# A change to a kernel

A Trainium2 kernel in Tile for eight cores. Each change is traced through the code before it is run; then its result is given, and at the end why.

## The inputs

From the reference program:

~~~python
kernel_name = 'mk_flamingo_gated_d2_seqx_r8_2fed6c'
~~~

The reference program's inputs, by name, type and shape, before any split over the cores:

~~~text
x: bfloat16 [8, 128, 256]
ctx_2048: bfloat16 [8, 128, 256]
g_xattn: bfloat16 [2]
g_ffn: bfloat16 [2]
L0_xattn_ssm_kernel: bfloat16 [16, 256]
L0_xattn_D: bfloat16 [16]
L0_ffn_w_gate: bfloat16 [256, 8]
L0_ffn_w_gate_up: bfloat16 [8, 256, 256]
L0_ffn_w_down: bfloat16 [8, 128, 256]
L0_ffn_w_sh_gate_up: bfloat16 [256, 1024]
L0_ffn_w_sh_down: bfloat16 [512, 256]
L1_ffn_w_router: bfloat16 [256, 32]
L1_ffn_corr_bias: bfloat16 [32]
L1_ffn_gate_w: bfloat16 [32, 256, 176]
L1_ffn_up_w: bfloat16 [32, 256, 176]
L1_ffn_down_w: bfloat16 [32, 176, 256]
L1_ffn_sh_gate_w: bfloat16 [256, 352]
L1_ffn_sh_up_w: bfloat16 [256, 352]
L1_ffn_sh_down_w: bfloat16 [352, 256]
~~~

## The kernel

This version passes the check below. Lines that stand in the diff are not repeated here, as marked.

~~~python
import concourse.bass as bass
import concourse.tile as tile
from concourse import mybir
from concourse.masks import make_identity
BF = mybir.dt.bfloat16
HF = mybir.dt.float16
F32 = mybir.dt.float32
F32R = mybir.dt.float32r
ALU = mybir.AluOpType
ACTF = mybir.ActivationFunctionType
AX = mybir.AxisListType
def input_shard_spec():
    b = ("core_a", "core_b", "hbm")
    return {"x": (b, None, None), "ctx_2048": (b, None, None)}
def bc(ap, axis, n):
    ap = ap.unsqueeze(axis)
    shape = list(ap.shape)
    shape[axis] = n
    return ap.to_broadcast(shape)
def kernel(tc, ins, outs):
    nc = tc.nc
    V, S, G, PE = nc.vector, nc.scalar, nc.gpsimd, nc.tensor
# ... lines 23 to 29 stand in the diff
            return PS.tile([128, n], dt, name=name, tag="b")
        def warm(lhsT, rhs, n):
# ... lines 32 to 56 stand in the diff
        nc.sync.dma_start(out=gates[:, 0:2], in_=ins["g_xattn"][:].unsqueeze(0).to_broadcast([128, 2]))
        nc.sync.dma_start(out=gates[:, 2:4], in_=ins["g_ffn"][:].unsqueeze(0).to_broadcast([128, 2]))
        d_sb = A.tile([128, 1], BF, name="d_sb")
        da = D[:]
        nc.sync.dma_start(out=d_sb[:], in_=bass.AP(da.tensor, 0, [[1, 16], [0, 8], [1, 1]]))
        nc.sync.dma_start(out=Ff[:, 0:127], in_=bass.AP(scr[:].tensor, 1, [[1, 128], [1, 127]]))
        idb = A.tile([128, 128], BF, name="idb")
        G.memset(idb[:], 0.0)
        G.affine_select(out=idb[:], in_=idb[:], pattern=[[-1, 128]], compare_op=ALU.not_equal, fill=1.0, base=0, channel_multiplier=1)
        tri = A.tile([128, 128], BF, name="tri")
        G.memset(tri[:], 1.0)
        G.affine_select(out=tri[:], in_=tri[:], pattern=[[1, 128]], compare_op=ALU.is_ge, fill=0.0, base=-127, channel_multiplier=1)
        wg0 = W.tile([128, 2, 8], BF, name="wg0")
        nc.sync.dma_start(out=wg0[:], in_=ins["L0_ffn_w_gate"][:, :].rearrange("(p k) e -> p k e", k=2))
        sgu0 = W.tile([128, 2, 1024], BF, name="sgu0")
        nc.sync.dma_start(out=sgu0[:], in_=ins["L0_ffn_w_sh_gate_up"][:, :].rearrange("(p k) f -> p k f", k=2))
        gu0 = W.tile([128, 8, 2, 256], BF, name="gu0")
        nc.sync.dma_start(out=gu0[:].rearrange("p e k f -> p e (k f)"), in_=ins["L0_ffn_w_gate_up"][:, :, :].rearrange("e (p k) f -> p e (k f)", k=2))
        sd0 = W.tile([128, 4, 256], BF, name="sd0")
        nc.sync.dma_start(out=sd0[:], in_=ins["L0_ffn_w_sh_down"][:, :].rearrange("(b p) h -> p b h", p=128))
        wd0 = W.tile([128, 8, 256], BF, name="wd0")
        nc.sync.dma_start(out=wd0[:], in_=ins["L0_ffn_w_down"][:, :, :].rearrange("e p h -> p e h"))
        wr1 = W.tile([128, 2, 32], BF, name="wr1")
        nc.sync.dma_start(out=wr1[:], in_=ins["L1_ffn_w_router"][:, :].rearrange("(p k) e -> p k e", k=2))
        cb1 = W.tile([128, 32], BF, name="cb1")
        nc.sync.dma_start(out=cb1[:], in_=ins["L1_ffn_corr_bias"][:].unsqueeze(0).to_broadcast([128, 32]))
        sg1 = W.tile([128, 2, 352], BF, name="sg1")
# ... lines 84 to 93 stand in the diff
            g_t = W.tile([128, 8, 2, 176], BF, name=f"gw{c}")
            nc.sync.dma_start(out=g_t[:].rearrange("p e k m -> p e (k m)"),
                              in_=ins["L1_ffn_gate_w"][8 * c:8 * c + 8, :, :].rearrange("e (p k) m -> p e (k m)", k=2))
            u_t = W.tile([128, 8, 2, 176], BF, name=f"uw{c}")
# ... lines 98 to 121 stand in the diff
                S.activation(out=dummy[:], in_=eps[:], func=table)
            V.reciprocal(mv[:, 1:2], sd[:])
            return mv
        crev = A.tile([128, 2, 128], BF, name="crev")
        pst = list(ctx_sb[:].ap[0])
        for lb in range(2):
            V.tensor_copy(crev[:, lb, :], bass.AP(ctx_sb[:].tensor, ctx_sb[:].offset + lb * 128 + 127, [pst, [-1, 128]]))
        cps = bank(BF, "cps")
        for lb in range(2):
# ... lines 131 to 144 stand in the diff
            sl = Ft[:, 4 * pp:4 * pp + 4, 0:128]
            V.tensor_tensor(out=sl, in0=sl, in1=bc(tri[:], 1, 4), op=ALU.mult)
        qr = {}
        def qrep(pp):
            rp = bank(F32, "rp")
            for ph in range(2):
                PE.matmul(rp[:, ph * 256:ph * 256 + 256], lhsT=Rp[:, pp * 2 + ph, :], rhs=q0[:], start=True, stop=True)
            qr[pp] = A.tile([128, 512], F32, name=f"qr{pp}")
            S.copy(out=qr[pp][:], in_=rp[:])
        ys = {}
        def ymm(pp):
            y = ys[pp] = bank(F32, "y")
            for ph in range(2):
                p = pp * 2 + ph
                for h2 in range(2):
                    h = 2 * p + h2
                    rows = slice(64 * h2, 64 * h2 + 64)
                    PE.matmul(y[rows, ph * 256:ph * 256 + 256], lhsT=kv[:, 0, h, :, :].rearrange("p i j -> p (i j)"), rhs=Ft[:, h, :], start=True, stop=False)
                    PE.matmul(y[rows, ph * 256 + 128:ph * 256 + 256], lhsT=kv[:, 1, h, :, :].rearrange("p i j -> p (i j)"), rhs=Ft[:, h, 0:128], start=False, stop=True)
        order = [1, 2, 3, 0]
        yqs = {}
        def yqmul(pp):
            yqs[pp] = R.tile([128, 512], F32R, name="yq", tag="yq")
            V.tensor_tensor(out=yqs[pp][:], in0=ys[pp][:], in1=qr[pp][:], op=ALU.mult)
        def ored(pp):
            for ph in range(2):
# ... lines 171 to 226 stand in the diff
        mq = A.tile([128, 128], HF, name="mq")
        G.memset(mq[:], 0.0)
        G.affine_select(out=mq[:], in_=mq[:], pattern=[[-1, 128]], compare_op=ALU.is_ge, fill=-40000.0, base=0, channel_multiplier=1)
        mk = A.tile([128, 128], HF, name="mk")
        G.memset(mk[:], 0.0)
# ... lines 232 to 239 stand in the diff
            xv = xn[:].rearrange("p (a k) -> p k a", k=2)
            for k in range(2):
                PE.transpose(tp[:, k * 128:(k + 1) * 128], xv[:, k, :], idh[:])
            xT = A.tile([128, 2, 128], HF, name=nm)
            V.tensor_copy(xT[:].rearrange("p a b -> p (a b)"), tp[:, 0:256])
            return xT
        xT = ln_T(x1, "xT0", ACTF.Silu)
        lg = bank(F32, "lg")
        for k in range(2):
            PE.matmul(lg[:, 0:8], lhsT=xT[:, k, :], rhs=wg0[:, k, :], start=(k == 0), stop=(k == 1))
        def proj(dst, wsel):
            for b in range(4):
# ... lines 252 to 315 stand in the diff
        for g in range(4):
            sq = bank(F32, "sq")
            PE.matmul(sq[:], lhsT=idh[:], rhs=bc(mq[:], 1, 4), start=True, stop=False)
            sqs.append(sq)
        mv = ln_stats(x2[:], ACTF.Exp)
        qn = A.tile([128, 256], BF, name="qn")
        V.tensor_scalar(out=qn[:], in0=x2[:], scalar1=mv[:, 0:1], scalar2=mv[:, 1:2], op0=ALU.subtract, op1=ALU.mult)
        qps = bank(BF, "qps")
        for lb in range(2):
            PE.transpose(qps[:, lb * 128:(lb + 1) * 128], qn[:, lb * 128:(lb + 1) * 128], idb[:])
        qT = A.tile([128, 2, 128], BF, name="qT")
        V.tensor_copy(qT[:].rearrange("p a b -> p (a b)"), qps[:, 0:256])
        nm = A.tile([128, 16], BF, name="nm")
        for g in range(4):
            lb = g // 2
            PE.matmul(sqs[g][:], lhsT=qT[:, lb, :], rhs=kbd[:, lb, (g % 2) * 4:(g % 2) * 4 + 4, :], start=False, stop=True)
        sks = {}
        def scores(g):
            lb = g // 2
            sk = sks[g] = bank(F32, "sk")
            PE.matmul(sk[:], lhsT=idh[:], rhs=bc(mk[:], 1, 4), start=True, stop=False, skip_group_check=True)
            for hh in range(4):
                PE.matmul(sk[:, hh * 128:(hh + 1) * 128], lhsT=kbd[:, lb, (4 * g + hh) % 8, :], rhs=qT[:, lb, :], start=False, stop=False, skip_group_check=True)
        def negmax(g):
            with nc.allow_low_precision("the row maximum may be rounded to bf16"):
                V.tensor_reduce(out=nm[:, 4 * g:4 * g + 4], in_=sqs[g][:].rearrange("p (a b) -> p a b", a=4), axis=AX.X, op=ALU.max, negate=True)
        mpss = {}
        def mtr(lb):
            mpss[lb] = bank(BF, "mps")
            PE.transpose(mpss[lb][0:8, 0:128], nm[:, 8 * lb:8 * lb + 8], idb[:])
        def mev(lb):
            V.tensor_copy(mT[0:8, lb, :], mpss[lb][0:8, 0:128])
        pTs = {}
        def expo(g):
            lb = g // 2
            for hh in range(4):
                hr = (4 * g + hh) % 8
                PE.matmul(sks[g][:, hh * 128:(hh + 1) * 128], lhsT=idb[:, hr:hr + 1].to_broadcast([128, 128]), rhs=mT[:, lb, :], start=False, stop=True, skip_group_check=True)
            pTs[g] = R.tile([128, 4, 128], BF, name="pT", tag="pT")
            S.activation(out=pTs[g][:].rearrange("p a b -> p (a b)"), in_=sks[g][:], func=ACTF.Exp, scale=0.25)
# ... lines 356 to 446 stand in the diff
        pa = A.tile([128, 8, 2], F32, name="pa")
        ga = A.tile([128, 8], F32, name="ga")
        gb = A.tile([128, 8], F32, name="gb")
        g8 = A.tile([128, 8], F32, name="g8")
# ... lines 451 to 457 stand in the diff
        s4 = sf[:].rearrange("p (g a b) -> p g a b", g=8, a=2)
        V.tensor_tensor(out=pm[:], in0=s4[:, :, :, 0], in1=s4[:, :, :, 1], op=ALU.max)
        V.tensor_tensor(out=pa[:], in0=s4[:, :, :, 0], in1=s4[:, :, :, 1], op=ALU.add)
        gu(-1)
        silu(-1)
        gu(0)
        silu(0)
        V.tensor_tensor(out=ga[:], in0=pm[:, :, 0], in1=pm[:, :, 1], op=ALU.add)
        V.tensor_tensor(out=gb[:], in0=pa[:, :, 0], in1=pa[:, :, 1], op=ALU.max)
        V.tensor_tensor(out=ga[:], in0=ga[:], in1=gb[:], op=ALU.max)
        V.max(out=g8[:], in_=ga[:])
        prod(-1)
        V.tensor_scalar(out=pen[:], in0=ga[:], scalar1=g8[:, 3:4], scalar2=-1e30, op0=ALU.is_lt, op1=ALU.mult)
        V.tensor_tensor(out=mk_[:].rearrange("p (g a) -> p g a", g=8), in0=sf[:].rearrange("p (g a) -> p g a", g=8), in1=bc(pen[:], 2, 4), op=ALU.add)
# ... lines 472 to 505 stand in the diff
        with tc.collective(replica_groups=[list(range(8))], shared_outs=[every[:]], sems=1) as cc:
            (recv,) = cc.sems
            cc.remote_dma_broadcast_einops(every[:], y[:], remote_sem=recv, repeat="R p f -> S p R f")
            cc.wait_inc(recv, 16, acquire=[every[:]])
        nc.sync.dma_start(out=out[:, :, :].rearrange("r p f -> p r f"), in_=every[:])
~~~

## The check

Each version is built for the chip and then run in the instruction-level simulator with its race detector on. The run must end, and the outputs must be finite and agree with the reference within bounds. A version can fail by a data race, a semaphore race, a deadlock, NaN or inf, wrong values, a read of memory that it has not written, or a refusal by the build. The simulator fills memory that was never written with NaN and refuses most reads of bytes that still belong to an earlier tile. Tile gives a tile its slot at its first write; tiles of one tag take their slots in the order in which the code first writes them, while other ready work may be reordered; a deadlock over slots is found when the kernel is built.

## Change 1, to the kernel above

~~~diff
--- before.py
+++ after.py
@@ -23,7 +23,7 @@
     out = outs[0]
     x, ctx = ins["x"], ins["ctx_2048"]
     ker, D = ins["L0_xattn_ssm_kernel"], ins["L0_xattn_D"]
-    with tc.sbuf_pool(name="w", bufs=1) as W, tc.sbuf_pool(name="a", bufs=1) as A, tc.sbuf_pool(name="r", bufs=3) as R, \
+    with tc.sbuf_pool(name="w", bufs=1) as W, tc.sbuf_pool(name="a", bufs=1) as A, tc.sbuf_pool(name="r", bufs=3) as R, tc.sbuf_pool(name="p4", bufs=5) as P4, \
             tc.psum_pool(name="ps", bufs=8) as PS, tc.tile_pool(name="dr", bufs=1, space=bass.MemoryType.DRAM) as DR, tc.manual_schedule():
         def bank(dt=F32, name="bank"):
             n = 512 if dt in (F32, F32R) else 1024
@@ -32,25 +32,25 @@
             junk = bank(F32, "junk")
             for _ in range(n):
                 PE.matmul(junk[:, 0:rhs.free_size()], lhsT=lhsT, rhs=rhs, start=True, stop=True)
+        z = A.tile([1, 128], BF, name="z")
+        V.memset(z[:], 0.0)
         ctx_sb = A.tile([128, 256], BF, name="ctx_sb")
         nc.sync.dma_start(out=ctx_sb[:], in_=ctx[0])
+        kr = ker[:, :]
+        scr = DR.tile([1, 256], BF, name="scr")
         x_sb = A.tile([128, 256], BF, name="x_sb")
         nc.scalar.dma_start(out=x_sb[:], in_=x[0])
-        z = A.tile([1, 128], BF, name="z")
-        V.memset(z[:], 0.0)
+        nc.scalar.dma_start(out=scr[:, 128:256], in_=kr[0:1, 0:128])
+        nc.scalar.dma_start(out=scr[:, 0:128], in_=z[:])
         wz = A.tile([128, 512], BF, name="wz")
         V.memset(wz[:], 0.0)
         eps = A.tile([128, 1], F32, name="eps")
         V.memset(eps[:], 1e-5)
         dummy = A.tile([128, 1], F32, name="dummy")
         S.activation(out=dummy[:], in_=eps[:], func=ACTF.Sqrt)
-        kr = ker[:, :]
         Ft = A.tile([128, 16, 256], BF, name="Ft")
         Ff = Ft[:].rearrange("p h c -> p (h c)")
         nc.sync.dma_start(out=Ff[:, 1024:2560], in_=bass.AP(kr.tensor, 1024 - 127, [[1, 128], [1, 1536]]))
-        scr = DR.tile([1, 256], BF, name="scr")
-        nc.scalar.dma_start(out=scr[:, 128:256], in_=kr[0:1, 0:128])
-        nc.scalar.dma_start(out=scr[:, 0:128], in_=z[:])
         nc.scalar.dma_start(out=Ff[:, 127:1024], in_=bass.AP(kr.tensor, 0, [[1, 128], [1, 897]]))
         nc.sync.dma_start(out=Ff[:, 2560:4096], in_=bass.AP(kr.tensor, 2560 - 127, [[1, 128], [1, 1536]]))
         gates = A.tile([128, 4], BF, name="gates")
@@ -84,10 +84,8 @@
         su1 = W.tile([128, 2, 352], BF, name="su1")
         nc.sync.dma_start(out=sg1[:], in_=ins["L1_ffn_sh_gate_w"][:, :].rearrange("(p k) f -> p k f", k=2))
         nc.sync.dma_start(out=su1[:], in_=ins["L1_ffn_sh_up_w"][:, :].rearrange("(p k) f -> p k f", k=2))
-        sd1 = W.tile([128, 3, 256], BF, name="sd1")
-        shd = ins["L1_ffn_sh_down_w"]
-        nc.sync.dma_start(out=sd1[:, 0:2, :], in_=shd[0:256, :].rearrange("(b p) h -> p b h", p=128))
-        nc.sync.dma_start(out=sd1[0:96, 2, :], in_=shd[256:352, :])
+        sd1 = W.tile([128, 4, 256], BF, name="sd1")
+        nc.sync.dma_start(out=sd1[0:88, :, :], in_=ins["L1_ffn_sh_down_w"][:, :].rearrange("(p j) h -> p j h", j=4))
         gw, uw, dw = [], [], []
         dflat = ins["L1_ffn_down_w"][:, :, :].rearrange("e m h -> (e m) h")
         for c in range(4):
@@ -98,24 +96,32 @@
             nc.sync.dma_start(out=u_t[:].rearrange("p e k m -> p e (k m)"),
                               in_=ins["L1_ffn_up_w"][8 * c:8 * c + 8, :, :].rearrange("e (p k) m -> p e (k m)", k=2))
             d_t = W.tile([128, 11, 256], BF, name=f"dw{c}")
-            nc.sync.dma_start(out=d_t[:], in_=dflat[1408 * c:1408 * c + 1408, :].rearrange("(b p) h -> p b h", p=128))
+            nc.sync.dma_start(out=d_t[:], in_=dflat[1408 * c:1408 * c + 1408, :].rearrange("(p j) h -> p j h", j=11))
             gw.append(g_t); uw.append(u_t); dw.append(d_t)
-        warm(wz[:, 0:128], wz[:], 6)
-        sel = A.tile([128, 8, 144], F32R, name="sel")
-        V.memset(sel[:].bitcast(F32), 0.0)
-        selF = sel[:].rearrange("p a b -> p (a b)")
+        warm(wz[:, 0:128], wz[:], 5)
         idh = A.tile([128, 128], HF, name="idh")
         V.tensor_copy(idh[:], idb[:])
+        sel = A.tile([128, 8, 144], F32R, name="sel")
+        selF = sel[:].rearrange("p a b -> p (a b)")
+        G.memset(sel[:].bitcast(F32), 0.0)
         s0 = A.tile([128, 16], F32, name="s0")
         V.tensor_reduce(out=s0[:].rearrange("q (h j) -> q h j", h=2), in_=idb[:].rearrange("q (h i j) -> q h j i", h=2, i=8), axis=AX.X, op=ALU.add)
         Rp = A.tile([128, 8, 128], F32R, name="Rp")
         Rp3 = Rp[:].rearrange("q p (r j) -> q (p r) j", j=8)
+        V.tensor_copy(Rp3[:, 0:64, :], bc(idb[:, 0:64], 2, 8))
         G.tensor_copy(Rp3[:, 64:128, :], bc(idb[:, 64:128], 2, 8))
-        def ln_stats(src, table):
-            st = R.tile([128, 6], F32, name="st", tag="st")
-            V.bn_stats(out=st[:], in_=src)
+        hs = A.tile([128, 16], F32, name="hs")
+        V.tensor_reduce(out=hs[:], in_=idb[:].rearrange("q (h i) -> q h i", h=16), axis=AX.X, op=ALU.add)
+        hmf = A.tile([128, 8], F32, name="hmf")
+        V.tensor_reduce(out=hmf[:], in_=idb[:].rearrange("q (p r) -> q p r", p=8), axis=AX.X, op=ALU.add)
+        hmb = A.tile([128, 8], BF, name="hmb")
+        def ln_stats(src, table, stats=None):
+            if stats is None:
+                st = R.tile([128, 6], F32, name="st", tag="st")
+                V.bn_stats(out=st[:], in_=src)
+                stats = st[:]
             mv = R.tile([128, 2], F32, name="mv", tag="mv")
-            V.bn_aggr(out=mv[:], in_=st[:])
+            V.bn_aggr(out=mv[:], in_=stats)
             sd = R.tile([128, 1], F32, name="sd", tag="sd")
             S.activation(out=sd[:], in_=mv[:, 1:2], func=ACTF.Sqrt, bias=eps[:, 0:1])
             if table is not None:
@@ -131,14 +137,17 @@
             PE.transpose(cps[:, 256 + lb * 128:256 + (lb + 1) * 128], crev[:, lb, :], idb[:])
         cTr = A.tile([128, 2, 128], BF, name="cTr")
         S.copy(out=cTr[:].rearrange("p a b -> p (a b)"), in_=cps[:, 256:512])
-        V.tensor_copy(Rp3[:, 0:64, :], bc(idb[:, 0:64], 2, 8))
-        mv = ln_stats(x_sb[:], None)
+        st = A.tile([128, 6], F32, name="st0")
+        V.bn_stats(out=st[:], in_=x_sb[:])
+        mv = A.tile([128, 2], F32, name="mv0")
+        V.bn_aggr(out=mv[:], in_=st[:])
+        sd = A.tile([128, 1], F32, name="sd_0")
+        S.activation(out=sd[:], in_=mv[:, 1:2], func=ACTF.Sqrt, bias=eps[:, 0:1])
+        warm(wz[:, 0:128], wz[:], 2)
         q0 = A.tile([128, 256], F32R, name="q0")
-        V.tensor_scalar(out=q0[:], in0=x_sb[:], scalar1=mv[:, 0:1], scalar2=mv[:, 1:2], op0=ALU.subtract, op1=ALU.mult)
-        warm(wz[:, 0:128], wz[:], 3)
         kv = A.tile([128, 2, 16, 8, 8], HF, name="kv")
-        def kvmul(eng, hh):
-            for lb in range(2):
+        def kvmul(eng, hh, lbs=(0, 1)):
+            for lb in lbs:
                 cc = cTr[:, lb, :].rearrange("p (h i) -> p h i", h=16)[:, hh:hh + 4, :]
                 eng.tensor_tensor(out=kv[:, lb, hh:hh + 4, :, :], in0=bc(cc, 3, 8), in1=bc(cc, 2, 8), op=ALU.mult)
         def trimul(pp):
@@ -171,56 +180,57 @@
                 p = pp * 2 + ph
                 PE.matmul(o0[:, 0:256], lhsT=selF[:, p * 128:(p + 1) * 128], rhs=yqs[pp][:, ph * 256:ph * 256 + 256],
                           start=(pp == order[0] and ph == 0), stop=(pp == order[-1] and ph == 1))
+        kvmul(V, 4, (0,))
+        V.reciprocal(mv[:, 1:2], sd[:])
+        kvmul(G, 8)
+        V.tensor_scalar(out=q0[:], in0=x_sb[:], scalar1=mv[:, 0:1], scalar2=mv[:, 1:2], op0=ALU.subtract, op1=ALU.mult)
         qrep(1)
         qrep(2)
-        kvmul(V, 4)
-        kvmul(G, 8)
+        kvmul(V, 4, (1,))
         trimul(1)
         ymm(1)
-        V.tensor_copy(sel[:, :, 0:16], bc(s0[:], 1, 8))
-        qrep(3)
         kvmul(V, 12)
         trimul(2)
         ymm(2)
+        qrep(3)
         qrep(0)
-        o0 = bank(F32, "o0")
+        V.tensor_copy(sel[:, :, 0:16], bc(s0[:], 1, 8))
         yqmul(1)
         kvmul(G, 0)
         kq = A.tile([128, 256], F32R, name="kq")
         G.tensor_tensor(out=kq[:], in0=q0[:].bitcast(F32), in1=ctx_sb[:], op=ALU.mult)
-        hs = A.tile([128, 16], F32, name="hs")
-        V.tensor_reduce(out=hs[:], in_=idb[:].rearrange("q (h i) -> q h i", h=16), axis=AX.X, op=ALU.add)
         bd = A.tile([128, 128], F32R, name="bd")
         G.tensor_scalar(out=bd[:].rearrange("p (h i) -> p h i", h=16), in0=bc(hs[:], 2, 8), scalar1=d_sb[:, 0:1], scalar2=None, op0=ALU.mult)
+        G.tensor_copy(hmb[:], hmf[:])
+        cT = A.tile([128, 2, 128], BF, name="cT")
+        cps2 = bank(BF, "cps2")
+        for lb in range(2):
+            PE.transpose(cps2[:, lb * 128:(lb + 1) * 128], ctx_sb[:, lb * 128:(lb + 1) * 128], idb[:])
+        S.copy(out=cT[:].rearrange("p a b -> p (a b)"), in_=cps2[:, 0:256])
         tg = A.tile([128, 4], F32, name="tg")
         S.activation(out=tg[:], in_=gates[:], func=ACTF.Tanh)
+        S.activation(out=dummy[:], in_=eps[:], func=ACTF.Sqrt)
         trimul(3)
         ymm(3)
+        yqmul(2)
+        o0 = bank(F32, "o0")
         ored(1)
-        yqmul(2)
         trimul(0)
         ymm(0)
         ored(2)
         dps = bank(F32, "dps")
         PE.matmul(dps[:, 0:256], lhsT=bd[:], rhs=kq[:], start=True, stop=True)
-        cT = A.tile([128, 2, 128], BF, name="cT")
-        cps2 = bank(BF, "cps2")
-        for lb in range(2):
-            PE.transpose(cps2[:, lb * 128:(lb + 1) * 128], ctx_sb[:, lb * 128:(lb + 1) * 128], idb[:])
-        S.copy(out=cT[:].rearrange("p a b -> p (a b)"), in_=cps2[:, 0:256])
         yqmul(3)
         ored(3)
+        yqmul(0)
+        ored(0)
         t1 = A.tile([128, 256], F32, name="t1")
         V.tensor_tensor(out=t1[:], in0=dps[:, 0:256], in1=ctx_sb[:], op=ALU.mult)
-        yqmul(0)
-        ored(0)
         xd = A.tile([128, 256], F32, name="xd")
         V.scalar_tensor_tensor(out=xd[:], in0=t1[:], scalar=tg[:, 0:1], in1=x_sb[:], op0=ALU.mult, op1=ALU.add)
-        warm(selF[:, 0:128], yqs[0][:], 6)
+        warm(selF[:, 0:128], yqs[0][:], 5)
         x1 = A.tile([128, 256], F32, name="x1")
         V.scalar_tensor_tensor(out=x1[:], in0=o0[:, 0:256], scalar=tg[:, 0:1], in1=xd[:], op0=ALU.mult, op1=ALU.add)
-        hmb = A.tile([128, 8], BF, name="hmb")
-        hmf = A.tile([128, 8], F32, name="hmf")
         vaug = A.tile([128, 16, 17], BF, name="vaug")
         G.memset(vaug[:, :, 16:17], 1.0)
         G.tensor_copy(vaug[:, :, 0:16], ctx_sb[:].rearrange("p (h d) -> p h d", h=16))
@@ -232,8 +242,11 @@
         G.affine_select(out=mk[:], in_=mk[:], pattern=[[1, 128]], compare_op=ALU.is_ge, fill=-40000.0, base=0, channel_multiplier=-1)
         mT = A.tile([128, 2, 128], BF, name="mT")
         G.memset(mT[:], 0.0)
-        def ln_T(src, nm, table):
-            mv = ln_stats(src[:], table)
+        kbd = A.tile([128, 2, 8, 128], BF, name="kbd")
+        for lb in range(2):
+            G.tensor_tensor(out=kbd[:, lb, :, :], in0=bc(cT[:, lb, :], 1, 8), in1=bc(hmb[:], 2, 128), op=ALU.mult)
+        def ln_T(src, nm, table, stats=None):
+            mv = ln_stats(src[:], table, stats)
             xn = R.tile([128, 256], HF, name="xn", tag="xn")
             V.tensor_scalar(out=xn[:], in0=src[:], scalar1=mv[:, 0:1], scalar2=mv[:, 1:2], op0=ALU.subtract, op1=ALU.mult)
             tp = bank(HF, "tp")
@@ -252,64 +265,83 @@
                 for k in range(2):
                     PE.matmul(dst[:, b * 128:(b + 1) * 128], lhsT=wsel(b, k), rhs=xT[:, k, :], start=(k == 0), stop=(k == 1))
         gps, ups, sls = [], [], []
-        for unit in range(3):
-            gp, up = bank(F32, "gp"), bank(F32, "up")
-            if unit == 0:
-                proj(gp, lambda b, k: sgu0[:, k, b * 128:(b + 1) * 128])
-                proj(up, lambda b, k: sgu0[:, k, 512 + b * 128:512 + (b + 1) * 128])
-            else:
-                e0 = (unit - 1) * 4
-                proj(gp, lambda b, k: gu0[:, e0 + b, k, 0:128])
-                proj(up, lambda b, k: gu0[:, e0 + b, k, 128:256])
-            gps.append(gp); ups.append(up)
-        lgs = A.tile([128, 8], F32, name="lgs")
-        V.tensor_copy(lgs[:], lg[:, 0:8])
-        m8 = A.tile([128, 8], F32, name="m8")
-        V.max(out=m8[:], in_=lgs[:])
-        df = A.tile([128, 1], F32, name="df")
-        V.tensor_tensor(out=df[:], in0=m8[:, 0:1], in1=m8[:, 1:2], op=ALU.subtract)
-        th = A.tile([128, 1], F32, name="th")
-        S.activation(out=th[:], in_=df[:], func=ACTF.Tanh, scale=0.5)
-        for unit in range(3):
+        def gate(unit):
+            gp = bank(F32, "gp")
+            e0 = (unit - 1) * 4
+            proj(gp, (lambda b, k: sgu0[:, k, b * 128:(b + 1) * 128]) if unit == 0 else (lambda b, k: gu0[:, e0 + b, k, 0:128]))
+            gps.append(gp)
+        def up(unit):
+            up_ = bank(F32, "up")
+            e0 = (unit - 1) * 4
+            proj(up_, (lambda b, k: sgu0[:, k, 512 + b * 128:512 + (b + 1) * 128]) if unit == 0 else (lambda b, k: gu0[:, e0 + b, k, 128:256]))
+            ups.append(up_)
+        def silu0(unit):
             sl_ = R.tile([128, 512], HF, name="sl", tag="sl")
             S.activation(out=sl_[:], in_=gps[unit][:], func=ACTF.Silu)
             sls.append(sl_)
-        w2 = A.tile([128, 1], F32, name="w2")
-        V.tensor_scalar(out=w2[:], in0=th[:], scalar1=-0.5, scalar2=0.5, op0=ALU.mult, op1=ALU.add)
-        c0a = A.tile([128, 8], F32, name="c0a")
-        V.tensor_scalar(out=c0a[:], in0=lgs[:], scalar1=m8[:, 0:1], scalar2=th[:], op0=ALU.is_equal, op1=ALU.mult)
-        c0b = A.tile([128, 8], F32, name="c0b")
-        V.tensor_scalar(out=c0b[:], in0=lgs[:], scalar1=m8[:, 1:2], scalar2=w2[:], op0=ALU.is_ge, op1=ALU.mult)
-        c0 = A.tile([128, 8], HF, name="c0")
-        V.tensor_tensor(out=c0[:], in0=c0a[:], in1=c0b[:], op=ALU.add)
-        cp = bank(HF, "cp")
-        PE.transpose(cp[0:8, 0:128], c0[:], idh[:])
         acts = [R.tile([128, 4, 128], BF, name="act", tag="act") for _ in range(3)]
         def actmul(unit):
             V.tensor_tensor(out=acts[unit][:].rearrange("p a b -> p (a b)"), in0=sls[unit][:], in1=ups[unit][:], op=ALU.mult)
-        actmul(0)
-        c0T = A.tile([8, 128], HF, name="c0T")
-        V.tensor_copy(c0T[:], cp[0:8, 0:128])
-        for unit in (1, 2):
+        f0 = None
+        def down0(unit):
+            for b in range(4):
+                w = sd0[:, b, :] if unit == 0 else wd0[:, (unit - 1) * 4 + b, :]
+                PE.matmul(f0[:, 0:256], lhsT=acts[unit][:, b, :], rhs=w, start=(unit == 0 and b == 0), stop=(unit == 2 and b == 3))
+        cbs = {}
+        def comb(unit):
             cbp = bank(F32, "cbp")
             for b in range(4):
                 e = (unit - 1) * 4 + b
                 PE.matmul(cbp[:, b * 128:(b + 1) * 128], lhsT=idh[0:8, e:e + 1].to_broadcast([8, 128]), rhs=c0T[:], start=True, stop=True)
-            V.tensor_tensor(out=sls[unit][:], in0=sls[unit][:], in1=cbp[:], op=ALU.mult)
-            actmul(unit)
+            cbs[unit] = R.tile([128, 512], HF, name="cbs", tag="cbs")
+            S.copy(out=cbs[unit][:], in_=cbp[:])
+        def slmul(unit):
+            V.tensor_tensor(out=sls[unit][:], in0=sls[unit][:], in1=cbs[unit][:], op=ALU.mult)
+        lgs = A.tile([128, 8], F32, name="lgs")
+        m8 = A.tile([128, 8], F32, name="m8")
+        df = A.tile([128, 1], F32, name="df")
+        th = A.tile([128, 1], F32, name="th")
+        w2 = A.tile([128, 1], F32, name="w2")
+        c0a = A.tile([128, 8], F32, name="c0a")
+        c0b = A.tile([128, 8], F32, name="c0b")
+        c0 = A.tile([128, 8], HF, name="c0")
+        c0T = A.tile([8, 128], HF, name="c0T")
+        gate(0)
+        V.tensor_copy(lgs[:], lg[:, 0:8])
+        V.max(out=m8[:], in_=lgs[:])
+        V.tensor_tensor(out=df[:], in0=m8[:, 0:1], in1=m8[:, 1:2], op=ALU.subtract)
+        S.activation(out=th[:], in_=df[:], func=ACTF.Tanh, scale=0.5)
+        silu0(0)
+        up(0)
+        gate(1)
+        silu0(1)
+        V.tensor_scalar(out=w2[:], in0=th[:], scalar1=-0.5, scalar2=0.5, op0=ALU.mult, op1=ALU.add)
+        V.tensor_scalar(out=c0a[:], in0=lgs[:], scalar1=m8[:, 0:1], scalar2=th[:], op0=ALU.is_equal, op1=ALU.mult)
+        V.tensor_scalar(out=c0b[:], in0=lgs[:], scalar1=m8[:, 1:2], scalar2=w2[:], op0=ALU.is_ge, op1=ALU.mult)
+        V.tensor_tensor(out=c0[:], in0=c0a[:], in1=c0b[:], op=ALU.add)
+        cp = bank(HF, "cp")
+        PE.transpose(cp[0:8, 0:128], c0[:], idh[:])
+        up(1)
+        gate(2)
+        V.tensor_copy(c0T[:], cp[0:8, 0:128])
+        actmul(0)
+        comb(1)
+        silu0(2)
+        up(2)
+        comb(2)
+        S.activation(out=dummy[:], in_=eps[:], func=ACTF.Sqrt)
+        slmul(1)
+        actmul(1)
+        slmul(2)
+        actmul(2)
         f0 = bank(F32, "f0")
-        for unit in range(3):
-            for b in range(4):
-                w = sd0[:, b, :] if unit == 0 else wd0[:, (unit - 1) * 4 + b, :]
-                PE.matmul(f0[:, 0:256], lhsT=acts[unit][:, b, :], rhs=w, start=(unit == 0 and b == 0), stop=(unit == 2 and b == 3))
+        down0(0)
+        warm(wz[:, 0:128], wz[:], 2)
+        down0(1)
+        warm(wz[:, 0:128], wz[:], 1)
+        down0(2)
         x2 = A.tile([128, 256], F32, name="x2")
         V.scalar_tensor_tensor(out=x2[:], in0=f0[:, 0:256], scalar=tg[:, 2:3], in1=x1[:], op0=ALU.mult, op1=ALU.add)
-        with nc.allow_low_precision("0/1 mask"):
-            V.tensor_reduce(out=hmf[:], in_=idb[:].rearrange("q (p r) -> q p r", p=8), axis=AX.X, op=ALU.add)
-        G.tensor_copy(hmb[:], hmf[:])
-        kbd = A.tile([128, 2, 8, 128], BF, name="kbd")
-        for lb in range(2):
-            G.tensor_tensor(out=kbd[:, lb, :, :], in0=bc(cT[:, lb, :], 1, 8), in1=bc(hmb[:], 2, 128), op=ALU.mult)
         af = acts[2][:].rearrange("p a b -> p (a b)")
         warm(af[:, 0:128], af, 4)
         sqs = []
@@ -356,91 +388,93 @@
         def pvmm(g):
             for hh in range(4):
                 h = 4 * g + hh
-                PE.matmul(pv[:, h * 17:(h + 1) * 17], lhsT=pTs[g][:, hh, :], rhs=vaug[:, h, :], start=True, stop=True)
+                PE.matmul(pvs[g // 2][:, (h % 8) * 17:(h % 8 + 1) * 17], lhsT=pTs[g][:, hh, :], rhs=vaug[:, h, :], start=True, stop=True)
+        x3 = A.tile([128, 256], F32, name="x3")
+        rs = A.tile([128, 16], F32, name="rs")
+        st3 = A.tile([128, 2, 6], F32, name="st3")
+        def fin(half):
+            pv3 = pvs[half][:, 0:136].rearrange("p (h d) -> p h d", h=8)
+            c = slice(128 * half, 128 * half + 128)
+            r_ = rs[:, 8 * half:8 * half + 8]
+            V.reciprocal(r_, pv3[:, :, 16])
+            V.tensor_tensor(out=x3[:, c].rearrange("p (h d) -> p h d", h=8), in0=pv3[:, :, 0:16], in1=bc(r_, 2, 16), op=ALU.mult)
+            V.scalar_tensor_tensor(out=x3[:, c], in0=x3[:, c], scalar=tg[:, 1:2], in1=x2[:, c], op0=ALU.mult, op1=ALU.add)
+            V.bn_stats(out=st3[:, half, :], in_=x3[:, c])
+        pvs = {}
         negmax(0)
         negmax(1)
         scores(0)
         scores(1)
         mtr(0)
+        mev(0)
         negmax(2)
-        mev(0)
         negmax(3)
         expo(0)
         expo(1)
         scores(2)
         scores(3)
-        pv = bank(F32, "pv")
-        pvmm(0)
+        pvs[0] = bank(F32, "pv")
         mtr(1)
         mev(1)
+        pvmm(0)
+        pvmm(1)
         expo(2)
         expo(3)
-        pvmm(1)
+        fin(0)
+        pvs[1] = bank(F32, "pv")
         pvmm(2)
         pvmm(3)
+        S.activation(out=dummy[:], in_=eps[:], func=ACTF.Sqrt)
         pf = pTs[3][:].rearrange("p a b -> p (a b)")
         warm(pf[:, 0:128], pf, 8)
-        pv3 = pv[:, 0:272].rearrange("p (h d) -> p h d", h=16)
-        rs = A.tile([128, 16], F32, name="rs")
-        V.reciprocal(rs[:], pv3[:, :, 16])
-        x3 = A.tile([128, 256], F32, name="x3")
-        V.tensor_tensor(out=x3[:].rearrange("p (h d) -> p h d", h=16), in0=pv3[:, :, 0:16], in1=bc(rs[:], 2, 16), op=ALU.mult)
-        V.scalar_tensor_tensor(out=x3[:], in0=x3[:], scalar=tg[:, 1:2], in1=x2[:], op0=ALU.mult, op1=ALU.add)
-        yT = ln_T(x3, "xT1", ACTF.Silu)
+        fin(1)
+        yT = ln_T(x3, "xT1", ACTF.Silu, st3[:])
         rl = bank(F32, "rl")
         for k in range(2):
             PE.matmul(rl[:, 0:32], lhsT=yT[:, k, :], rhs=wr1[:, k, :], start=(k == 0), stop=(k == 1))
-        act = A.tile([128, 47 * 128], BF, name="act1")
-        SH0 = 44 * 128
-        pend = {}
-        def gu(pr):
-            gp, up = bank(F32, "gp"), bank(F32, "up")
-            for t, w, ws in ((gp, gw, sg1), (up, uw, su1)):
-                for k in range(2):
-                    rhs = ws[:, k, :] if pr < 0 else w[pr // 4][:, (pr % 4) * 2:(pr % 4) * 2 + 2, k, :]
-                    PE.matmul(t[:, 0:352], lhsT=yT[:, k, :], rhs=rhs, start=(k == 0), stop=(k == 1))
-            pend[pr] = (gp, up)
-        def silu(pr):
-            gp, up = pend[pr]
-            s_ = R.tile([128, 352], BF, name="s1", tag="s1")
-            S.activation(out=s_[:], in_=gp[:, 0:352], func=ACTF.Silu)
-            pend[pr] = (s_, up)
-        def prod(pr):
-            s_, up = pend[pr]
-            c = SH0 if pr < 0 else pr * 352
-            V.tensor_tensor(out=act[:, c:c + 352], in0=s_[:], in1=up[:, 0:352], op=ALU.mult)
-        def route(pr):
-            for i in range(2):
-                e = 2 * pr + i
-                aa = act[:, e * 176:(e + 1) * 176]
-                V.tensor_scalar(out=aa, in0=aa, scalar1=cmb[:, e:e + 1], scalar2=None, op0=ALU.mult)
-        def prodroute(pr):
-            s_, up = pend[pr]
-            for i in range(2):
-                e = 2 * pr + i
-                V.scalar_tensor_tensor(out=act[:, e * 176:(e + 1) * 176], in0=up[:, i * 176:(i + 1) * 176], scalar=cmb[:, e:e + 1],
-                                       in1=s_[:, i * 176:(i + 1) * 176], op0=ALU.mult, op1=ALU.mult)
-        blocks = [(b, 128, sd1[:, b - 44, :]) for b in (44, 45)] + [(46, 96, sd1[0:96, 2, :])] + [(b, 128, dw[b // 11][:, b % 11, :]) for b in range(44)]
-        nd = [0]
-        groups = []
-        fo = None
-        def tgroup(n):
-            blks = blocks[nd[0]:nd[0] + n]
-            nd[0] += n
-            tp = bank(BF, "atp")
-            for i, (b, w_, _) in enumerate(blks):
-                PE.transpose(tp[0:w_, i * 128:(i + 1) * 128], act[:, b * 128:b * 128 + w_], idb[:])
-            aT = R.tile([128, 4, 128], BF, name="aT", tag="aT")
-            if all(w_ == 128 for _, w_, _ in blks):
-                V.tensor_copy(aT[:, 0:n, :].rearrange("p a b -> p (a b)"), tp[:, 0:n * 128])
-            else:
-                for i, (_, w_, _) in enumerate(blks):
-                    V.tensor_copy(aT[0:w_, i, :], tp[0:w_, i * 128:(i + 1) * 128])
-            groups.append((blks, aT))
-        def dgroup():
-            blks, aT = groups.pop(0)
-            for i, (b, w_, w) in enumerate(blks):
-                PE.matmul(fo[:, 0:256], lhsT=aT[0:w_, i, :], rhs=w, start=(b == 44), stop=(b == 43))
+        blocks = [(c, j) for c in range(4) for j in range(11)]
+        units = [blocks[4 * n:4 * n + 4] for n in range(11)]
+        pend, prods, fin_ = {}, {}, {}
+        def wsel(t, c, j, k):
+            w = t[c][:, :, k, :].rearrange("p e (m j) -> p e m j", j=11)
+            return w[:, :, :, j]
+        def gu(n):
+            gp, up_ = bank(F32, "gp"), bank(F32, "up")
+            for t, w, ws in ((gp, gw, sg1), (up_, uw, su1)):
+                for i in range(4):
+                    for k in range(2):
+                        if n < 0:
+                            lhsT, rows = ws[:, k, :].rearrange("p (m j) -> p m j", j=4)[:, :, i], 88
+                        else:
+                            lhsT, rows = wsel(w, *units[n][i], k), 128
+                        PE.matmul(t[0:rows, i * 128:(i + 1) * 128], lhsT=lhsT, rhs=yT[:, k, :], start=(k == 0), stop=(k == 1))
+            pend[n] = (gp, up_)
+        def silu(n):
+            gp, up_ = pend[n]
+            rows = 88 if n < 0 else 128
+            s_ = R.tile([128, 512], BF, name="s1", tag="s1")
+            S.activation(out=s_[0:rows, :], in_=gp[0:rows, :], func=ACTF.Silu)
+            pend[n] = (s_, up_)
+        def prod(n):
+            s_, up_ = pend[n]
+            rows = 88 if n < 0 else 128
+            prods[n] = P4.tile([128, 4, 128], BF, name="prod", tag="prod")
+            V.tensor_tensor(out=prods[n][0:rows].rearrange("p a b -> p (a b)"), in0=s_[0:rows, :], in1=up_[0:rows, :], op=ALU.mult)
+        def route(n):
+            i = 0
+            while i < 4:
+                c, j0 = units[n][i]
+                m = sum(1 for (cc, _) in units[n] if cc == c)
+                V.tensor_tensor(out=prods[n][:, i:i + m, :], in0=prods[n][:, i:i + m, :], in1=bc(cbS[:, c, :], 1, m), op=ALU.mult)
+                i += m
+        def down(n):
+            for i in range(4):
+                if n < 0:
+                    lhsT, w = prods[n][0:88, i, :], sd1[0:88, i, :]
+                else:
+                    c, j = units[n][i]
+                    lhsT, w = prods[n][:, i, :], dw[c][:, j, :]
+                PE.matmul(fo[:, 0:256], lhsT=lhsT, rhs=w, start=(n < 0 and i == 0), stop=(n == 10 and i == 3))
         sc = A.tile([128, 32], F32, name="sc")
         sf = A.tile([128, 32], F32, name="sf")
         pm = A.tile([128, 8, 2], F32, name="pm")
@@ -451,7 +485,9 @@
         pen = A.tile([128, 8], F32, name="pen")
         mk_ = A.tile([128, 32], F32, name="msk")
         e8 = A.tile([128, 8], F32, name="e8")
-        cmb = A.tile([128, 32], F32, name="cmb")
+        cmb = A.tile([128, 32], HF, name="cmb")
+        cmT = A.tile([32, 128], HF, name="cmT")
+        cbS = A.tile([128, 4, 128], HF, name="cbS")
         S.activation(out=sc[:], in_=rl[:, 0:32], func=ACTF.Tanh, scale=0.5)
         V.tensor_scalar(out=sc[:], in0=sc[:], scalar1=0.5, scalar2=0.5, op0=ALU.mult, op1=ALU.add)
         V.tensor_tensor(out=sf[:], in0=sc[:], in1=cb1[:], op=ALU.add)
@@ -472,34 +508,33 @@
         gu(1)
         silu(1)
         V.max(out=e8[:], in_=mk_[:])
+        V.scalar_tensor_tensor(out=cmb[:], in0=mk_[:], scalar=e8[:, 5:6], in1=sc[:], op0=ALU.is_ge, op1=ALU.mult)
         prod(0)
-        V.scalar_tensor_tensor(out=cmb[:], in0=mk_[:], scalar=e8[:, 5:6], in1=sc[:], op0=ALU.is_ge, op1=ALU.mult)
         fo = bank(F32, "fo")
-        tgroup(3)
+        down(-1)
+        cmp = bank(HF, "cmp")
+        PE.transpose(cmp[0:32, 0:128], cmb[:], idh[:])
+        S.copy(out=cmT[:], in_=cmp[0:32, 0:128])
+        gu(2)
+        cbp = bank(F32, "cbp1")
+        for c in range(4):
+            PE.matmul(cbp[:, c * 128:(c + 1) * 128], lhsT=bc(idh[0:32, 8 * c:8 * c + 8], 2, 16), rhs=cmT[:], start=True, stop=True)
+        S.copy(out=cbS[:].rearrange("p a b -> p (a b)"), in_=cbp[:])
+        prod(1)
         route(0)
-        gu(2)
         silu(2)
-        dgroup()
-        prodroute(1)
-        for pr in range(3, 16):
-            gu(pr)
-            silu(pr)
-            ready = 3 + (pr - 1) * 352 // 128
-            while ready - nd[0] >= 4:
-                tgroup(4)
-            prodroute(pr - 1)
-            while len(groups) > 1:
-                dgroup()
-        tgroup(4)
-        prodroute(15)
-        while groups:
-            dgroup()
-        while nd[0] < 47:
-            tgroup(min(4, 47 - nd[0]))
-            if len(groups) > 1:
-                dgroup()
-        while groups:
-            dgroup()
+        route(1)
+        for n in range(3, 11):
+            gu(n)
+            silu(n)
+            prod(n - 1)
+            route(n - 1)
+            down(n - 3)
+        prod(10)
+        route(10)
+        down(8)
+        down(9)
+        down(10)
         y = A.tile([128, 256], BF, name="yout")
         V.scalar_tensor_tensor(out=y[:], in0=fo[:, 0:256], scalar=tg[:, 3:4], in1=x3[:], op0=ALU.mult, op1=ALU.add)
         every = A.tile([128, 8, 256], BF, name="every")
~~~

### Trace

1. The diff, hunk by hunk.
 - New pool `P4` (5 buffers).
 - `z`, `scr` and its two fills move up the queues.
 - `sd1` becomes `[128,4,256]`, row map `(p j)`; `dw` gets row map `(p j)`, j=11.
 - `sel` is zeroed on G; all Rp copies come early; `hs`, `hmf`, `hmb` move up; `ln_stats` takes `stats`.
 - The first norm is inlined; `kvmul` takes `lbs`.
 - The attention order is reshuffled; `cT`, `kbd` move up.
 - Layer 0 FFN is interleaved, with `cbs` copies.
 - `pv` is split into two banks, with `fin` and `st3`.
 - Layer 1 FFN is computed hidden-major: no `act1`, `tgroup` or `aT`; new `prods`, `cmT`, `cbS`.

2. `scr`. Are its bytes written before `Ff[:, 0:127]` reads them? `scr[:, 128:256]` comes from `ker`, `scr[:, 0:128]` from `z`, and `V.memset(z[:], 0.0)` precedes. The read covers flat elements 1 to 254. Both fills are issued earlier in code and the read names the same DRAM tensor, so Tile sets the wait.

3. `sel`. `G.memset(sel[:].bitcast(F32), 0.0)` covers 8x144, then V writes `sel[:, :, 0:16]` after it on another engine. Both are tracked accesses to one tile. GpSimd on SBUF fp32 is legal. The first reader, `ored(1)`, comes after both.

4. Norm and q0. `mv[:,1:2]` is variance, `sd` is its root, and `V.reciprocal(mv[:, 1:2], sd[:])` precedes the `q0` line. `Rp3` 0:64 is on V, 64:128 on G, both before `qrep`. Heads: ymm(1) needs 4..7, from `kvmul(V, 4, (0,))` and `(1,)`; ymm(2) needs 8..11 from G; ymm(3) needs 12..15; ymm(0) needs 0..3 from `kvmul(G, 0)`. All precede their readers.

5. PSUM slots, attention. First writes in order: junk, cps, junk, rp1, rp2, y1, y2, rp3, rp0, cps2, y3, o0, y0, dps, junk. Eight slots: rp0 needs the first junk, cps2 needs cps (copied to `cTr`), y3 needs a junk, o0 needs rp1 (copied), y0 rp2 (copied), dps y1 (`yqmul(1)`, earlier). Nothing waits on a later instruction. Tag `yq`, 3 slots: `yqmul(0)` needs slot of yqs[1], last read by `ored(1)`, earlier on PE.

6. `hmf` loses `allow_low_precision`. Could the build refuse? Its output is F32 with 0/1 sums, the form of the `s0` reduction, so nothing is low precision. `hmb` is copied from `hmf` before `kbd` reads it; `cT` is copied by S before as well.

7. Layer 0 FFN. Is any bank cycle possible? First writes: tp, lg, gp0, up0, gp1, cp, up1, gp2, cbp, up2, cbp, f0. The ninth, cbp(1), needs tp (already evacuated); up2 needs lg (copied to `lgs`); cbp(2) needs gp0 (silu0(0)); f0 needs up0 (`actmul(0)`). Each reader stands earlier in code. PE waits at `comb(1)` for `c0T`, which V forms from cp, itself transposed before up(1); V needs nothing later from PE for it. S runs silu 0, silu 1, copy, silu 2, copy: no crossing. `sl`, `act` take three slots each, `cbs` two of three.

8. f0 accumulation: start at unit 0 b 0, stop at unit 2 b 3, and the `warm` calls between go to other banks. The Trainium skill's PSUM page says a first matmul clears bits only in its own bank, so f0 keeps its bits.

9. Self-attention. `pvs[g // 2][:, (h % 8) * 17 ...]` ends at column 136, as `fin` reads 0:136. Each product is one start/stop matmul, so cleared bits of neighbours do not matter. `fin(0)` reads bank 0 after pvmm(1), while pvmm(2) writes another bank. `pT`, 3 slots: expo(3) needs pT of group 0, read by pvmm(0) already issued. `mps1` precedes pv0 in first writes; both take freed banks. `nm` 8:16 is complete before mtr(1).

10. `st3`: both halves are written by `fin(0)` and `fin(1)` before `bn_aggr` takes `[128,2,6]`. Equal chunks of 128 merge to 256. `x3` halves are both written before `ln_T`.

11. Layer 1 indices. Does the hidden row match between up and down? `dw` partition p, block j holds row 11p+j of 1408; with p = 16e+m this is 176e + 11m + j. `wsel` takes element `(m j)`, i.e. 11m+j of expert e, and its `[128,8,16]` columns number 16e+m. They agree. For p=127, j=10: 1407, the last row. Shared: `sd1` row 4p+j, `ws` column 4m+i, 88x4=352. They agree, and rows 88 to 127 are never read.

12. Is the three-dimensional stationary operand legal? Partition is dim 0, and later dims are steps 352 and 11 inside the row, within 2816 elements. It counts 128 columns, output 128x128. `bc(idh[0:32, ...], 2, 16)` gives 32 rows by 128 columns with step 0. The partition rule of the Trainium skill's SBUF page holds; no printed line forbids a second free dim.

13. Routing weights. cbp column block c, partition 16e+m, equals `cmT[8c+e, token]`. `route` for unit 2: blocks (0,8),(0,9),(0,10),(1,0): m=3 with c=0, then m=1 with c=1. Unit 10: c=3, m=4. `cmb` in fp16 holds sigmoid-sized values. `cmT` is written by S on 32 rows, all that are read.

14. Slots of layer 1. `s1`, 3: silu(2) needs s(-1), released by prod(-1). In trip n=3, live s are 3 and 2. `prod`, 5: at n=6, prod(5) finds 3 and 4 live, as down(2) was issued in the previous trip; at n=10 likewise. Banks: fo is live, plus gp/up of n and n-1, five in all; before the loop gu(1), fo, cmp, gu(2), cbp1: with up0 released by prod(0), seven at most. No cycle.

15. `fo`: start at n=-1 i=0, then units 0..7 in the loop, 8, 9, 10 after, stop at n=10 i=3. All 44 blocks plus 4 shared appear once. Unit -1 uses rows 0:88 of `s_`, `up_`, `prods`, `sd1`, all written. Four groups share a gp bank, but each closes before the next starts, so clearing the bits does no harm.

16. Space: `act1` (12032 bytes) and `aT` (3072) go; prods 5120, `cbs` 3072, `cbS` 1024, `sd1` 512 and about 960 for `s1` come. Net smaller.

17. No fault was met. The riskiest new access is the strided `wsel` stationary operand against the re-tiled `dw`; it closes on `rearrange("(p j) h -> p j h", j=11)` with 176 = 16x11. The remaining doubt is builder acceptance of that operand and of three-dimensional `st3`. The forecast is a pass.

Verdict before the run: it passes the check (chance of passing: 82 in 100).

### Result

The version was refused by the build.

~~~text
AssertionError: matmul: the stationary operand (lhsT) lowers to [[2816, 128], [352, 8], [11, 16]], which must be a [K, M] pattern with exactly one free dimension (got 3 dims including the partition dim); slice or rearrange lhsT so its free dims merge (the compiler back end: "RHS AP can only have one free dimension")
~~~

## Trying a fix

The message names a stationary operand [[2816, 128], [352, 8], [11, 16]] and allows one free dimension. That is `wsel`: a row of `g_t` or `u_t` holds 8 x 2 x 176 = 2816 elements, experts lie 352 apart because `k` stands between them, and the step for `m` is 11. Sixteen steps of 11 make 176, not 352, so the two dims cannot merge. Step 12 wrongly took the operand as legal. The new `lhsT=wsel(...)` sets this off. With `k` outside the experts, 8 x 176 is one run and step 11 counts 128 columns. The same slip stands in `bc(idh[0:32, 8 * c:8 * c + 8], 2, 16)`, steps 1 and 0, which needs a written-out copy. The layout change keeps the hidden-major order and the `dw` row map.

~~~diff
--- before.py
+++ after.py
@@ -90,10 +90,12 @@
         dflat = ins["L1_ffn_down_w"][:, :, :].rearrange("e m h -> (e m) h")
         for c in range(4):
-            g_t = W.tile([128, 8, 2, 176], BF, name=f"gw{c}")
-            nc.sync.dma_start(out=g_t[:].rearrange("p e k m -> p e (k m)"),
-                              in_=ins["L1_ffn_gate_w"][8 * c:8 * c + 8, :, :].rearrange("e (p k) m -> p e (k m)", k=2))
-            u_t = W.tile([128, 8, 2, 176], BF, name=f"uw{c}")
-            nc.sync.dma_start(out=u_t[:].rearrange("p e k m -> p e (k m)"),
-                              in_=ins["L1_ffn_up_w"][8 * c:8 * c + 8, :, :].rearrange("e (p k) m -> p e (k m)", k=2))
+            g_t = W.tile([128, 2, 8, 176], BF, name=f"gw{c}")
+            for k in range(2):
+                nc.sync.dma_start(out=g_t[:, k, :, :],
+                                  in_=ins["L1_ffn_gate_w"][8 * c:8 * c + 8, :, :].rearrange("e (p k) m -> p k e m", k=2)[:, k, :, :])
+            u_t = W.tile([128, 2, 8, 176], BF, name=f"uw{c}")
+            for k in range(2):
+                nc.sync.dma_start(out=u_t[:, k, :, :],
+                                  in_=ins["L1_ffn_up_w"][8 * c:8 * c + 8, :, :].rearrange("e (p k) m -> p k e m", k=2)[:, k, :, :])
             d_t = W.tile([128, 11, 256], BF, name=f"dw{c}")
             nc.sync.dma_start(out=d_t[:], in_=dflat[1408 * c:1408 * c + 1408, :].rearrange("(p j) h -> p j h", j=11))
@@ -437,6 +439,6 @@
         pend, prods, fin_ = {}, {}, {}
         def wsel(t, c, j, k):
-            w = t[c][:, :, k, :].rearrange("p e (m j) -> p e m j", j=11)
-            return w[:, :, :, j]
+            w = t[c][:, k, :, :].rearrange("p e m -> p (e m)").rearrange("p (q j) -> p j q", j=11)
+            return w[:, j, :]
         def gu(n):
             gp, up_ = bank(F32, "gp"), bank(F32, "up")
@@ -489,4 +491,6 @@
         cmT = A.tile([32, 128], HF, name="cmT")
         cbS = A.tile([128, 4, 128], HF, name="cbS")
+        rep16 = A.tile([32, 512], HF, name="rep16")
+        G.tensor_copy(rep16[:].rearrange("p (e m) -> p e m", m=16), bc(idh[0:32, 0:32], 2, 16))
         S.activation(out=sc[:], in_=rl[:, 0:32], func=ACTF.Tanh, scale=0.5)
         V.tensor_scalar(out=sc[:], in0=sc[:], scalar1=0.5, scalar2=0.5, op0=ALU.mult, op1=ALU.add)
@@ -519,5 +523,5 @@
         cbp = bank(F32, "cbp1")
         for c in range(4):
-            PE.matmul(cbp[:, c * 128:(c + 1) * 128], lhsT=bc(idh[0:32, 8 * c:8 * c + 8], 2, 16), rhs=cmT[:], start=True, stop=True)
+            PE.matmul(cbp[:, c * 128:(c + 1) * 128], lhsT=rep16[:, c * 128:(c + 1) * 128], rhs=cmT[:], start=True, stop=True)
         S.copy(out=cbS[:].rearrange("p a b -> p (a b)"), in_=cbp[:])
         prod(1)
~~~

`wsel` now lowers to 128 partitions and one dim of step 11, count 128; element 176e + 11m + j is unchanged. `rep16` gives 32 rows by 128 adjacent columns, and the shared slice has step 4 alone. Eight more loads, each of three dims per side, and 1024 bytes for `rep16` are the additions. The new risk is a later fault that the refusal hid, such as the bank order or the three-dimensional `st3`; neither looks wrong, so a pass is likelier. Chance of passing: 76 in 100.

The patched version passed the check.

The build now accepts the operands and the check passes; the version was not run on a chip. The patch cures the fault for the check and keeps the hidden-major layout. It gives up the single load per weight tile, sixteen loads now standing for eight, and adds one GpSimd copy for `rep16`. No run tested the `rep16` hunk alone, so it is not proven that the `idh` broadcast would have been refused. The code shows no further place to mend.

## Why change 1 failed

The rule that decides comes from the build's message: the stationary operand may have a single free dimension after merging. Two free dims with counts above 1 merge only where the outer step equals the inner count times the inner step. Before the change layer 1 kept `yT[:, k, :]` and slices of `aT` stationary, each with one free dim, and the expert weights were the moving operand. By the same rule the `idh` broadcast cannot merge, though the build stopped before it.

On a chip. The build refuses this version, so no program exists and nothing reaches a chip.

The trace in hindsight. Step 12 went wrong. It asked "Is the three-dimensional stationary operand legal?" and closed because "no printed line forbids a second free dim". That closes on the absence of a rule, and the partition rule it cited governs which dim selects partitions, not how many free dims lhsT may have. Step 13 then checked the values of the `idh` broadcast, not its form. Step 17 kept "builder acceptance of that operand" as a doubt but still forecast a pass.

The printed code held a hint, though not the rule: other stationary operands have or merge to one free dim, such as `kv[:, 0, h, :, :].rearrange("p i j -> p (i j)")`, `idb[:, hr:hr + 1].to_broadcast([128, 128])` and `acts[unit][:, b, :]`, while `bc(mq[:], 1, 4)` stands as rhs. The doubt about three-dimensional `st3` in step 17 was unfounded: the patched version keeps it and passes.

To carry over. When a change brings in a new stationary operand, or alters its slice, its broadcast or the layout of its tile, write out the [step, count] list of each new lhsT and check that its free dims merge into one: for two dims with counts above 1 whose steps are not both zero, the outer step has to equal inner count times inner step.
